# A change to a kernel

A Trainium2 kernel in Tile. Each change is traced through the code before it is run; then its result is given, and at the end why.

## The inputs

From the reference program:

~~~python
kernel_name = 'mk_adaln_attn_ffn_d1_seqx_r4_589c89'
~~~

The reference program's inputs, by name, type and shape:

~~~text
x: float32 [8, 512, 256]
fside_16xSxS_0: float32 [16, 512, 512]
cond_64: float32 [8, 64]
mask_BxS_bk0: bool [8, 512]
L0_cond_g_in: float32 [256]
L0_cond_null_attn_bias: float32 [16]
L0_cond_Wq: float32 [256, 1024]
L0_cond_Wkv: float32 [256, 128]
L0_cond_Wo: float32 [1024, 256]
L0_cond_g_out: float32 [256]
L0_attn_Wq: float32 [256, 256]
L0_attn_bq: float32 [256]
L0_attn_Wdown: float32 [256, 64]
L0_attn_bdown: float32 [64]
L0_attn_Wup: float32 [64, 512]
L0_attn_bup: float32 [512]
L0_attn_Wout: float32 [256, 256]
L0_attn_bout: float32 [256]
L0_cond2_wt: float32 [8, 256]
L0_cond2_wg: float32 [8, 64]
L0_cond2_w_gate: float32 [8, 256, 128]
L0_cond2_w_up: float32 [8, 256, 128]
L0_cond2_w_down: float32 [8, 128, 256]
L0_cond2_sw_gate: float32 [256, 256]
L0_cond2_sw_up: float32 [256, 256]
L0_cond2_sw_down: float32 [256, 256]
L0_ffn_in_proj_w: float32 [768, 256]
L0_ffn_in_proj_b: float32 [768]
L0_ffn_out_proj_w: float32 [256, 256]
L0_ffn_out_proj_b: float32 [256]
L0_ffn_ln1_g: float32 [256]
L0_ffn_ln1_b: float32 [256]
L0_ffn_ln2_g: float32 [256]
L0_ffn_ln2_b: float32 [256]
L0_ffn_w_group: float32 [256, 4]
L0_ffn_b_group: float32 [4]
L0_ffn_w_expert: float32 [4, 256, 2]
L0_ffn_b_expert: float32 [4, 2]
L0_ffn_w1: float32 [8, 256, 512]
L0_ffn_b1: float32 [8, 512]
L0_ffn_w2: float32 [8, 512, 256]
L0_ffn_b2: float32 [8, 256]
~~~

## The kernel

This version passes the check below. Parts that the changes do not touch are left out, as marked.

~~~python
from contextlib import ExitStack
from itertools import chain
import concourse.bass as bass
import concourse.tile as tile
from concourse import mybir
from concourse.masks import make_identity
from concourse._compat import with_exitstack
F32 = mybir.dt.float32
U8 = mybir.dt.uint8
AF = mybir.ActivationFunctionType
ALU = mybir.AluOpType
AX = mybir.AxisListType
PSUM = bass.MemoryType.PSUM
P = 128
B, S, D = 8, 512, 256
NT = S // P
KD = D // P
H = 16
DH = 64
HD = 16
E = 8
F = 512
EPS = 1e-5
MASKED = -1.0e30
@with_exitstack
def tile_adaln_attn_ffn(ctx: ExitStack, tc: tile.TileContext, a: dict, out: bass.AP):
    nc = tc.nc
    def bc(ap, axis, n):
        v = ap.unsqueeze(axis)
        shape = list(v.shape)
        shape[axis] = n
        return v.to_broadcast(shape)
    def copy(k, dst, src):
        if k % 2:
            nc.scalar.copy(dst, src)
        else:
            nc.vector.tensor_copy(dst, src)
    def weave(main, side, n):
        for _ in main:
            for _ in range(n):
                next(side, None)
        for _ in side:
            pass
    keep = ctx.enter_context(tc.tile_pool(name="keep", bufs=1))
    ident = keep.tile([P, P], F32, name="ident", tag="ident")
    make_identity(nc, ident)
    cst = keep.tile([P, 270], F32, name="cst", tag="cst")
# ... lines 48 to 51 left out
    rank8, rank4, rank2 = cst[:, 256:264], cst[:, 264:268], cst[:, 268:270]
    mhalf = keep.tile([P, 4], F32, name="mhalf", tag="mhalf")
    nc.vector.memset(mhalf, -0.5)
    x1 = [keep.tile([P, NT, D], F32, name=f"x1_{b}", tag=f"x1_{b}") for b in range(B)]
    def ln_stats(pool, srcs):
        n = len(srcs)
        mv = pool.tile([P, n, 2], F32, name="ln_mv", tag="ln_mv", bufs=3)
        for t, s in enumerate(srcs):
            st = pool.tile([P, 6], F32, name="ln_st", tag="ln_st", bufs=3)
            nc.vector.bn_stats(st, s)
            nc.vector.bn_aggr(mv[:, t, :], st)
        ve = pool.tile([P, n], F32, name="ln_ve", tag="ln_ve", bufs=3)
        nc.vector.tensor_scalar(ve, mv[:, :, 1], EPS, None, ALU.add)
        rs = pool.tile([P, n], F32, name="ln_rs", tag="ln_rs", bufs=3)
        nc.gpsimd.tensor_tensor(rs, ve, mhalf[:, :n], ALU.pow)
        return mv, rs
    def rows_of(vec, n=P):
        return vec.partition_broadcast(n)
    def cols_of(vec):
        return vec.rearrange("(k p) -> p k", p=P)
    with ExitStack() as ph:
        wp = ph.enter_context(tc.tile_pool(name="a_w", bufs=1, reuse_waits="tile"))
        kvp = ph.enter_context(tc.tile_pool(name="a_kv", bufs=1, reuse_waits="tile"))
        bp_ = ph.enter_context(tc.tile_pool(name="a_bias", bufs=4, reuse_waits="tile"))
        wk = ph.enter_context(tc.tile_pool(name="a_wk", bufs=2, reuse_waits="tile"))
        ps_s = ph.enter_context(tc.tile_pool(name="a_ps_s", bufs=2, space=PSUM))
        ps_t = ph.enter_context(tc.tile_pool(name="a_ps_t", bufs=2, space=PSUM))
        ps_o = ph.enter_context(tc.tile_pool(name="a_ps_o", bufs=2, space=PSUM))
        ps_m = ph.enter_context(tc.tile_pool(name="a_ps_m", bufs=2, space=PSUM))
        def wtile(shape, name):
            return wp.tile(shape, F32, name=name, tag=name)
        def load(name, shape, src, eng=None):
            t = wtile(shape, name)
            (eng or nc.sync).dma_start(t, src)
            return t
        def wload(name, src, cols):
            n = src.shape[0] // P
            return load(name, [P, n, cols], src.rearrange("(k p) n -> p k n", p=P))
        x_pairs = {}
        def load_x(i, bp):
            xp = wk.tile([P, 2, D], F32, name="xp", tag="xp", bufs=3)
            nc.sync.dma_start(
                xp, a["x"][2 * bp : 2 * bp + 2, i * P : (i + 1) * P, :].rearrange("b p c -> p b c")
            )
            x_pairs[i, bp] = xp
        load_x(0, 0)
        with nc.allow_non_contiguous_dma(reason="small vectors by partition"):
# ... lines 99 to 118 left out
        kT = [kvp.tile([65, S], F32, name=f"kT{b}", tag=f"kT{b}") for b in range(B)]
        vs = [kvp.tile([P, NT, DH], F32, name=f"v{b}", tag=f"v{b}") for b in range(B)]
        for b in range(B):
            m8 = wk.tile([65, S], U8, name="m8", tag="m8")
# ... lines 123 to 127 left out
        for k in range(KD):
            pr = wk.tile([P, H, DH], F32, name="wn_pr", tag="prod")
# ... lines 130 to 140 left out
        def load_bias(i):
            tiles = {}
            w = (i + 1) * P
            for g in range(2):
                for j in range(2):
                    bt = bp_.tile([P, 4, S], F32, name="bt", tag="bt")
# ... lines 147 to 159 left out
        def prepare(i, bp):
            xp = x_pairs[i, bp]
            mv, rs = ln_stats(wk, [xp[:, t, :] for t in range(2)])
            xh = wk.tile([P, 2, D], F32, name="xh", tag="xh", bufs=1)
# ... lines 164 to 168 left out
            pt = ps_m.tile([P, KD, 2, P], F32, name="pt_x", tag="m")
# ... lines 170 to 172 left out
            xT = wk.tile([P, KD, 2 * P], F32, name="xT", tag="xT")
# ... lines 174 to 177 left out
            pk = ps_m.tile([DH, 2, P], F32, name="pk", tag="m")
# ... lines 179 to 188 left out
            pv = ps_m.tile([P, 2, DH + H], F32, name="pv", tag="m")
# ... lines 190 to 199 left out
            nsn = wk.tile([P, 2, H], F32, name="nsn", tag="nsn")
# ... lines 201 to 206 left out
        def queries(xT):
            qT = {}
            for g in range(2):
                for j in range(2):
                    qT[g, j] = wk.tile([65, 4, 2 * P], F32, name="qT", tag="qT", bufs=4)
                    nc.gpsimd.memset(qT[g, j][64:65, :, :], 1.0)
                for c in range(2):
                    pq = ps_m.tile([P, 2, 2 * P], F32, name="pq", tag="m")
# ... lines 215 to 229 left out
        def attend(i, b, bl, qT, nsn, bias, oT):
            w = (i + 1) * P
            st = [
                {
                    n: wk.tile([P, 2, 4], F32, name=n, tag=n, bufs=3)
# ... lines 235 to 243 left out
            def scores(g, j):
                ss = rows[g, j] = []
                for h in range(4):
                    pss = ps_s.tile([P, S], F32, name="pss", tag="s")
# ... lines 248 to 254 left out
                    s = wk.tile([P, S], F32, name="s", tag="s", bufs=8)
# ... lines 256 to 278 left out
            def apply(g, j):
                ss = rows.pop((g, j))
                if j == 0:
                    pos[g] = ps_o.tile([P, 4 * P], F32, name="po", tag="o")
                for kt in range(i + 1):
                    pst = ps_t.tile([P, 4, P], F32, name="pst", tag="t")
                    for h in range(4):
                        nc.tensor.transpose(pst[:, h, :], ss[h][:, kt * P : (kt + 1) * P], ident)
                    pT = wk.tile([P, 4 * P], F32, name="pT", tag="pT", bufs=4)
# ... lines 288 to 295 left out
            def normalize(g):
# ... lines 297 to 301 left out
                prt = ps_m.tile([8, P], F32, name="prt", tag="m")
                nc.tensor.transpose(prt, rc.rearrange("p j h -> p (j h)"), ident)
                rT = wk.tile([8, P], F32, name="rT", tag="rT")
                nc.vector.tensor_copy(rT, prt)
                prb = ps_m.tile([P, 4, P], F32, name="prb", tag="m")
# ... lines 307 to 310 left out
                rb = wk.tile([P, 4 * P], F32, name="rb", tag="rb", bufs=1)
# ... lines 312 to 326 left out
        def over_heads(i, b, bl, oT):
            pc = ps_m.tile([P, D], F32, name="pc", tag="m")
# ... lines 329 to 332 left out
            cn = wk.tile([P, D], F32, name="cn", tag="cn", bufs=1)
            nc.vector.tensor_scalar(cn, pc, mv[:, 0, 0:1], rs[:, 0:1], ALU.subtract, ALU.mult)
            pct = ps_m.tile([P, KD, P], F32, name="pct", tag="m")
            for k in range(KD):
                nc.tensor.transpose(pct[:, k, :], cn[:, k * P : (k + 1) * P], ident)
            cT = wk.tile([P, KD, P], F32, name="cT", tag="cT")
# ... lines 339 to 341 left out
            qk = wk.tile([P, 2, H, HD], F32, name="qk", tag="qk")
            v = wk.tile([P, H, HD], F32, name="v_h", tag="v_h")
            pq = ps_m.tile([P, D], F32, name="pq_h", tag="m")
# ... lines 345 to 347 left out
            pl = ps_m.tile([64, P], F32, name="pl", tag="m")
            for k in range(KD):
                nc.tensor.matmul(pl, awd[:, k, :], cT[:, k, :], start=(k == 0), stop=(k == KD - 1))
            lat = wk.tile([64, P], F32, name="lat", tag="lat", bufs=1)
            nc.vector.tensor_scalar(lat, pl, bdown, None, ALU.add)
            pkv = ps_m.tile([P, H, 2, HD], F32, name="pkv", tag="m")
# ... lines 354 to 358 left out
            ra = wk.tile([P, 2 * H, HD], F32, name="ra", tag="ra", bufs=1)
            rb = wk.tile([P, 2 * H, HD], F32, name="rb_h", tag="rb_h", bufs=1)
# ... lines 361 to 371 left out
            at = wk.tile([P, H, H], F32, name="at", tag="at", bufs=1)
            kk = ra[:, H:, :]
            for c in range(4):
                pr = wk.tile([P, 4, H, HD], F32, name="pr", tag="prod")
# ... lines 376 to 379 left out
            hm = wk.tile([P, H], F32, name="hm", tag="hm")
# ... lines 381 to 383 left out
            hs = wk.tile([P, H], F32, name="hs", tag="hs")
# ... lines 385 to 388 left out
            oh = wk.tile([P, H, HD], F32, name="oh", tag="oh")
            vv = v.rearrange("p g d -> p d g")
            for c in range(4):
                pr = wk.tile([P, 4, HD, H], F32, name="pr2", tag="prod")
# ... lines 393 to 398 left out
        def into_x1(i, b, bl):
            oh = results.pop(0)
            poT = ps_m.tile([P, KD, P], F32, name="poT", tag="m")
# ... lines 402 to 404 left out
            ohT = wk.tile([P, KD, P], F32, name="ohT", tag="ohT", bufs=1)
            nc.scalar.copy(ohT, poT)
            px = ps_m.tile([P, D], F32, name="px", tag="m")
# ... lines 408 to 414 left out
        for _ in prepare(*steps[0]):
            pass
        bias = None
        behind = last = iter(())
        for n, (i, bp) in enumerate(steps):
            if bp == 0:
                bias = load_bias(i)
            nxt = steps[n + 1] if n + 1 < len(steps) else None
            if nxt:
                load_x(*nxt)
            xT, nsn = ready.pop((i, bp))
            qT = queries(xT)
            for bl in range(2):
                b = 2 * bp + bl
                if bl and nxt:
                    behind = chain(behind, prepare(*nxt))
                oT = wk.tile([P, 8, P], F32, name="oT", tag="oT", bufs=1)
                weave(attend(i, b, bl, qT, nsn, bias, oT), behind, 2)
                behind = chain(last, over_heads(i, b, bl, oT))
                last = into_x1(i, b, bl)
        for _ in chain(behind, last):
            pass
    mid = ctx.enter_context(tc.tile_pool(name="mid", bufs=1, reuse_waits="tile"))
    x2 = [mid.tile([P, NT, D], F32, name=f"x2_{b}", tag=f"x2_{b}") for b in range(B)]
    def transposed(pool, ps, src, tag, bufs=1):
        dst = pool.tile([P, KD, S], F32, name=tag, tag=tag, bufs=bufs)
        for k in range(KD):
            pt = ps.tile([P, NT, P], F32, name="pt_" + tag, tag="t")
            for t in range(NT):
                nc.tensor.transpose(pt[:, t, :], src[:, t, k * P : (k + 1) * P], ident)
            copy(k, dst[:, k, :], pt.rearrange("p t q -> p (t q)"))
        return dst
    def first_max(pool, src, rank, tag):
        p, n, w = src.shape
        m = pool.tile([p, n], F32, name="fm_m" + tag, tag="fm_m" + tag)
        nc.vector.tensor_reduce(m, src, AX.X, ALU.max)
        oh = pool.tile([p, n, w], F32, name="fm_o" + tag, tag="fm_o" + tag)
        nc.vector.tensor_tensor(oh, src, bc(m, 2, w), ALU.is_equal)
        nc.vector.tensor_tensor(oh, oh, bc(rank, 1, n), ALU.mult)
        r = pool.tile([p, n], F32, name="fm_r" + tag, tag="fm_r" + tag)
        nc.vector.tensor_reduce(r, oh, AX.X, ALU.max)
        nc.vector.tensor_tensor(oh, oh, bc(r, 2, w), ALU.is_equal)
        return oh, m
    with ExitStack() as ph:
        wp = ph.enter_context(tc.tile_pool(name="b_w", bufs=1, reuse_waits="tile"))
        wk = ph.enter_context(tc.tile_pool(name="b_wk", bufs=2, reuse_waits="tile"))
        ps_s = ph.enter_context(tc.tile_pool(name="b_ps_s", bufs=3, space=PSUM))
        ps_t = ph.enter_context(tc.tile_pool(name="b_ps_t", bufs=2, space=PSUM))
        ps_o = ph.enter_context(tc.tile_pool(name="b_ps_o", bufs=1, space=PSUM))
        ps_m = ph.enter_context(tc.tile_pool(name="b_ps_m", bufs=2, space=PSUM))
        def load(name, shape, src, eng=None):
            t = wp.tile(shape, F32, name=name, tag=name)
            (eng or nc.sync).dma_start(t, src)
            return t
        def wload(name, src, cols):
            n = src.shape[0] // P
            return load(name, [P, n, cols], src.rearrange("(k p) n -> p k n", p=P))
        with nc.allow_non_contiguous_dma(reason="small vectors by partition"):
            wtT = wload("wtT", a["wtT"], E)
            wgT = load("wgT", [64, E], a["wgT"], nc.scalar)
# ... lines 475 to 494 left out
        def route(b, xT):
            gb = wk.tile([64, P], F32, name="gb", tag="gb")
            nc.vector.tensor_copy(gb, gT[:, b : b + 1].to_broadcast([64, P]))
            pl = ps_m.tile([P, NT, E], F32, name="pl_r", tag="m")
            for t in range(NT):
                for k in range(KD):
                    nc.tensor.matmul(
                        pl[:, t, :], xT[:, k, t * P : (t + 1) * P], wtT[:, k, :], start=(k == 0), stop=False
                    )
                nc.tensor.matmul(pl[:, t, :], gb, wgT, start=False, stop=True)
            m = wk.tile([P, NT], F32, name="r_m", tag="r_m")
            nc.vector.tensor_reduce(m, pl, AX.X, ALU.max)
            sc = wk.tile([P, NT, E], F32, name="r_sc", tag="r_sc")
            nc.vector.tensor_tensor(sc, pl, bc(m, 2, E), ALU.subtract)
            nc.scalar.activation(sc, sc, AF.Exp, scale=0.5)
            nc.vector.tensor_reduce(m, sc, AX.X, ALU.add)
            nc.vector.reciprocal(m, m)
            nc.vector.tensor_tensor(sc, sc, bc(m, 2, E), ALU.mult)
            o1, m1 = first_max(wk, sc, rank8, "1")
            s2 = wk.tile([P, NT, E], F32, name="r_s2", tag="r_s2")
            nc.vector.scalar_tensor_tensor(s2, o1, -2.0, sc, ALU.mult, ALU.add)
            o2, m2 = first_max(wk, s2, rank8, "2")
            den = wk.tile([P, NT], F32, name="r_den", tag="r_den")
            nc.vector.tensor_tensor(den, m1, m2, ALU.add)
            nc.vector.tensor_scalar(den, den, 1e-20, None, ALU.add)
            nc.vector.reciprocal(den, den)
            nc.vector.tensor_tensor(m1, m1, den, ALU.mult)
            nc.vector.tensor_tensor(m2, m2, den, ALU.mult)
            nc.vector.tensor_tensor(o1, o1, bc(m1, 2, E), ALU.mult)
            nc.vector.tensor_tensor(o2, o2, bc(m2, 2, E), ALU.mult)
            nc.vector.tensor_tensor(o1, o1, o2, ALU.add)
            return o1
        def gated(xT, wg_, wu_):
            pg = ps_m.tile([P, S], F32, name="pg", tag="m")
            for k in range(KD):
                nc.tensor.matmul(pg, wg_[:, k, :], xT[:, k, :], start=(k == 0), stop=(k == KD - 1))
            hh = wk.tile([P, S], F32, name="hh", tag="hh", bufs=3)
            nc.scalar.mul(hh, pg, 0.01)
            nc.vector.tensor_tensor(hh, hh, pg, ALU.max)
            pu = ps_m.tile([P, S], F32, name="pu", tag="m")
            for k in range(KD):
                nc.tensor.matmul(pu, wu_[:, k, :], xT[:, k, :], start=(k == 0), stop=(k == KD - 1))
            nc.vector.tensor_tensor(hh, hh, pu, ALU.mult)
            return hh
        def experts(b, y):
            xT = transposed(wk, ps_t, x1[b], "x1T")
            cw = route(b, xT)
            hs = [gated(xT, swg[:, :, c * P : (c + 1) * P], swu[:, :, c * P : (c + 1) * P]) for c in range(2)]
            for u in range(2):
                pd = ps_m.tile([P, 2, D], F32, name="pd", tag="m")
                for t in range(2):
                    q = (2 * u + t) * P
                    for c in range(2):
                        nc.tensor.matmul(
                            pd[:, t, :], hs[c][:, q : q + P], swd[:, c, :], start=(c == 0), stop=(c == 1)
                        )
                nc.scalar.copy(y[:, 2 * u : 2 * u + 2, :], pd)
            yield
            for e in range(E):
                h = gated(xT, wge[e], wue[e])
                for u in range(2):
                    pd = ps_m.tile([P, 2, D], F32, name="pd", tag="m")
                    for t in range(2):
                        q = (2 * u + t) * P
                        nc.tensor.matmul(pd[:, t, :], h[:, q : q + P], wde[e], start=True, stop=True)
                    for t in range(2):
                        yt = y[:, 2 * u + t, :]
                        nc.vector.scalar_tensor_tensor(
                            yt, pd[:, t, :], cw[:, 2 * u + t, e : e + 1], yt, ALU.mult, ALU.add
                        )
                yield
        def self_attention(b, y):
            yT = transposed(wk, ps_t, y, "yT")
            v = wk.tile([P, NT, H * 32], F32, name="v_s", tag="v_s", bufs=1)
            for t in range(NT):
                pv = ps_m.tile([P, 512], F32, name="pv_s", tag="m")
# ... lines 571 to 576 left out
            for g in range(4):
                gs = slice(g * P, (g + 1) * P)
                pq = ps_m.tile([P, S], F32, name="pq_s", tag="m")
                for k in range(KD):
                    nc.tensor.matmul(pq, wqp[:, k, gs], yT[:, k, :], start=(k == 0), stop=(k == KD - 1))
                q = wk.tile([P, S], F32, name="q_s", tag="q_s")
                nc.vector.tensor_scalar(q, pq, bqp[:, g : g + 1], HD**-0.5, ALU.add, ALU.mult)
                pk = ps_m.tile([P, S], F32, name="pk_s", tag="m")
                for k in range(KD):
                    nc.tensor.matmul(pk, wkp[:, k, gs], yT[:, k, :], start=(k == 0), stop=(k == KD - 1))
                kk = wk.tile([P, S], F32, name="k_s", tag="k_s")
                nc.scalar.activation(kk, pk, AF.Identity, bias=bkp[:, g : g + 1])
                po = ps_o.tile([P, S], F32, name="po_s", tag="o")
                for pair in range(2):
                    pT = [
                        wk.tile([P, NT, S], F32, name="pT_s", tag="pT_s", bufs=4) for _ in range(2)
                    ]
                    for t in range(NT):
                        nm = wk.tile([P, 2], F32, name="nm", tag="nm", bufs=4)
                        for u in range(2):
                            r = slice((2 * pair + u) * 32, (2 * pair + u) * 32 + 32)
                            pss = ps_s.tile([P, S], F32, name="pss", tag="s")
# ... lines 599 to 602 left out
                            s = wk.tile([P, S], F32, name="s_s", tag="s_s", bufs=4)
                            nc.scalar.activation(s, pss, AF.Exp, bias=nm[:, u : u + 1])
                            pst = ps_t.tile([P, NT, P], F32, name="pst", tag="t")
# ... lines 606 to 619 left out
                oT = wk.tile([P, S], F32, name="oT_s", tag="oT_s", bufs=4)
                nc.scalar.copy(oT, po)
                prs = ps_m.tile([P, S], F32, name="prs", tag="m")
                nc.tensor.matmul(prs, selb, oT, start=True, stop=True)
                rs = wk.tile([P, S], F32, name="rs_s", tag="rs_s", bufs=1)
                nc.vector.reciprocal(rs, prs)
                nc.gpsimd.tensor_tensor(oT, oT, rs, ALU.mult)
                oTs.append(oT)
                yield
            for t in range(NT):
                px = ps_m.tile([P, D], F32, name="px_s", tag="m")
# ... lines 631 to 633 left out
                nc.vector.tensor_tensor(yt, px, yt, ALU.add)
                nc.gpsimd.tensor_tensor(yt, yt, bo_bc, ALU.add)
            mv, rs = ln_stats(wk, [y[:, t, :] for t in range(NT)])
            for t in range(NT):
                z = x2[b][:, t, :]
                nc.vector.tensor_scalar(
                    z, y[:, t, :], mv[:, t, 0:1], rs[:, t : t + 1], ALU.subtract, ALU.mult
                )
                nc.gpsimd.tensor_tensor(z, z, g1_bc, ALU.mult)
                nc.gpsimd.tensor_tensor(z, z, b1_bc, ALU.add)
        def mixed(b):
            if b == B:
                return None, iter(())
            y = wk.tile([P, NT, D], F32, name="y", tag="y")
            return y, experts(b, y)
        y, steps = mixed(0)
        for _ in steps:
# ... lines 651 to 655 left out
    with ExitStack() as ph:
        wp = ph.enter_context(tc.tile_pool(name="c_w", bufs=1, reuse_waits="tile"))
        wk = ph.enter_context(tc.tile_pool(name="c_wk", bufs=2, reuse_waits="tile"))
        ps_t = ph.enter_context(tc.tile_pool(name="c_ps_t", bufs=2, space=PSUM))
        ps_h = ph.enter_context(tc.tile_pool(name="c_ps_h", bufs=3, space=PSUM))
        ps_y = ph.enter_context(tc.tile_pool(name="c_ps_y", bufs=3, space=PSUM))
        def load(name, shape, src, eng=None):
            t = wp.tile(shape, F32, name=name, tag=name)
            (eng or nc.sync).dma_start(t, src)
            return t
        with nc.allow_non_contiguous_dma(reason="small vectors by partition"):
            wr = load("wr", [P, KD, 12], a["w_route"].rearrange("(k p) n -> p k n", p=P))
            b1c = load("b1c", [P, 4 * E], a["b1"].rearrange("e (c p) -> p (e c)", p=P), nc.scalar)
        br_bc = load("br_bc", [P, 12], rows_of(a["b_route"]), nc.scalar)
        b2r = load("b2r", [E, D], a["b2"], nc.scalar)
        g2_bc = load("g2_bc", [P, D], rows_of(a["ln2_g"]), nc.scalar)
        b2_bc = load("b2_bc", [P, D], rows_of(a["ln2_b"]), nc.scalar)
        w1, w2 = [], []
        for e in range(E):
            w1.append(load(f"w1_{e}", [P, KD, F], a["w1"][e].rearrange("(k p) f -> p k f", p=P)))
            w2.append(load(f"w2_{e}", [P, 4, D], a["w2"][e].rearrange("(c p) d -> p c d", p=P)))
        def route2(xT):
            pl = ps_t.tile([P, NT, 12], F32, name="pl_g", tag="t")
            for t in range(NT):
                for k in range(KD):
                    nc.tensor.matmul(
                        pl[:, t, :], xT[:, k, t * P : (t + 1) * P], wr[:, k, :], start=(k == 0), stop=(k == KD - 1)
                    )
            gl = wk.tile([P, NT, 4], F32, name="gl", tag="gl")
            nc.vector.tensor_tensor(gl, pl[:, :, 0:4], bc(br_bc[:, 0:4], 1, NT), ALU.add)
            el = wk.tile([P, NT * 4, 2], F32, name="el", tag="el")
            nc.vector.tensor_tensor(
                el.rearrange("p (t g) e -> p t (g e)", t=NT), pl[:, :, 4:12], bc(br_bc[:, 4:12], 1, NT), ALU.add
            )
            def best(l, rank, tag):
                p, n, w = l.shape
                m = wk.tile([p, n], F32, name="b_m" + tag, tag="b_m" + tag)
                nc.vector.tensor_reduce(m, l, AX.X, ALU.max)
                nc.vector.tensor_tensor(l, l, bc(m, 2, w), ALU.subtract)
                nc.scalar.activation(l, l, AF.Exp)
                nc.vector.tensor_reduce(m, l, AX.X, ALU.add)
                nc.vector.reciprocal(m, m)
                nc.vector.tensor_tensor(l, l, bc(m, 2, w), ALU.mult)
                return first_max(wk, l, rank, tag)
            og, pg = best(gl, rank4, "g")
            oe, pe = best(el, rank2, "e")
            nc.vector.tensor_tensor(og, og, bc(pg, 2, 4), ALU.mult)
            ogf = og.rearrange("p t g -> p (t g)")
            nc.vector.tensor_tensor(pe, pe, ogf, ALU.mult)
            nc.vector.tensor_tensor(oe, oe, bc(pe, 2, 2), ALU.mult)
            return oe.rearrange("p (t g) e -> p t (g e)", t=NT)
        def finish(b):
            xT = transposed(wk, ps_t, x2[b], "x2T", bufs=2)
            cw = route2(xT)
            pcT = ps_t.tile([E, NT, P], F32, name="pcT", tag="t")
            for t in range(NT):
                nc.tensor.transpose(pcT[:, t, :], cw[:, t, :], ident)
            cwT = wk.tile([E, NT, P], F32, name="cwT", tag="cwT")
            nc.vector.tensor_copy(cwT, pcT)
            acc = wk.tile([P, NT, D], F32, name="acc", tag="acc")
            for u in range(2):
                py = ps_y.tile([P, 2, D], F32, name="py", tag="y")
                for t in range(2):
                    nc.tensor.matmul(py[:, t, :], cwT[:, 2 * u + t, :], b2r, start=True, stop=True)
                nc.vector.tensor_tensor(
                    acc[:, 2 * u : 2 * u + 2, :], py, x2[b][:, 2 * u : 2 * u + 2, :], ALU.add
                )
            for e in range(E):
                h = wk.tile([P, 4, S], F32, name="h_e", tag="h_e", bufs=3)
                for c in range(4):
                    ph_ = ps_h.tile([P, S], F32, name="ph", tag="h")
                    for k in range(KD):
                        nc.tensor.matmul(
                            ph_, w1[e][:, k, c * P : (c + 1) * P], xT[:, k, :], start=(k == 0), stop=(k == KD - 1)
                        )
                    bcol = b1c[:, 4 * e + c : 4 * e + c + 1]
                    if c % 2:
                        nc.vector.tensor_scalar(h[:, c, :], ph_, bcol, 0.0, ALU.add, ALU.max)
                    else:
                        nc.scalar.activation(h[:, c, :], ph_, AF.Relu, bias=bcol)
                for u in range(2):
                    py = ps_y.tile([P, 2, D], F32, name="py", tag="y")
                    for t in range(2):
                        q = (2 * u + t) * P
                        for c in range(4):
                            nc.tensor.matmul(
                                py[:, t, :], h[:, c, q : q + P], w2[e][:, c, :], start=(c == 0), stop=(c == 3)
                            )
                    for t in range(2):
                        at_ = acc[:, 2 * u + t, :]
                        nc.vector.scalar_tensor_tensor(
                            at_, py[:, t, :], cw[:, 2 * u + t, e : e + 1], at_, ALU.mult, ALU.add
                        )
            mv, rs = ln_stats(wk, [acc[:, t, :] for t in range(NT)])
            for t in range(NT):
                z = acc[:, t, :]
                nc.vector.tensor_scalar(z, z, mv[:, t, 0:1], rs[:, t : t + 1], ALU.subtract, ALU.mult)
                nc.gpsimd.tensor_tensor(z, z, g2_bc, ALU.mult)
                nc.gpsimd.tensor_tensor(z, z, b2_bc, ALU.add)
                nc.gpsimd.tensor_tensor(z, z, x1[b][:, t, :], ALU.add)
            nc.sync.dma_start(out[b].rearrange("(t p) c -> p t c", p=P), acc)
        for b in range(B):
            finish(b)
def _arrays(i):
    import numpy as np
    f = {k: np.asarray(v) for k, v in i.items()}
    def heads32(w):
        p = np.zeros((w.shape[0], H, 32), w.dtype)
        p[:, :, :HD] = w.reshape(w.shape[0], H, HD)
        return p.reshape(w.shape[0], H * 32)
    wi, bi = f["L0_ffn_in_proj_w"], f["L0_ffn_in_proj_b"]
    o = {
# ... lines 768 to 835 left out
def kernel(**inputs):
# ... lines 837 to 842 left out
    for name, v in _arrays(inputs).items():
        arrays[f"in_{name}_dram"] = v
        args[name] = nc.dram_tensor(
            f"in_{name}_dram", v.shape, mybir.dt.from_np(v.dtype), kind="ExternalInput"
        ).ap()
    out = nc.dram_tensor("out_0_dram", (B, S, D), F32, kind="ExternalOutput").ap()
# ... lines 849 to 853 left out
~~~

## The check

Each version is built for the chip and then run in the instruction-level simulator with its race detector on. The run must end, and the outputs must be finite and agree with the reference within bounds. A version can fail by a data race, a semaphore race, a deadlock, NaN or inf, wrong values, a read of memory that it has not written, or a refusal by the build. The simulator fills memory that was never written with NaN and refuses most reads of bytes that still belong to an earlier tile. Tile gives a tile its slot at its first write; tiles of one tag take their slots in the order in which the code first writes them, while other ready work may be reordered; a deadlock over slots is found when the kernel is built.

## Change 1, to the kernel above

~~~diff
--- before.py
+++ after.py
@@ -7,6 +7,7 @@
 from concourse._compat import with_exitstack
 F32 = mybir.dt.float32
 U8 = mybir.dt.uint8
+I32 = mybir.dt.int32
 AF = mybir.ActivationFunctionType
 ALU = mybir.AluOpType
 AX = mybir.AxisListType
@@ -22,6 +23,10 @@
 F = 512
 EPS = 1e-5
 MASKED = -1.0e30
+TILE_BITS = 8
+TILE = 1 << TILE_BITS
+TILES = (B * S - E) // TILE + E
+ROW = 2 * D + 16
 @with_exitstack
 def tile_adaln_attn_ffn(ctx: ExitStack, tc: tile.TileContext, a: dict, out: bass.AP):
     nc = tc.nc
@@ -435,11 +440,37 @@
         for _ in chain(behind, last):
             pass
     mid = ctx.enter_context(tc.tile_pool(name="mid", bufs=1, reuse_waits="tile"))
-    x2 = [mid.tile([P, NT, D], F32, name=f"x2_{b}", tag=f"x2_{b}") for b in range(B)]
-    def transposed(pool, ps, src, tag, bufs=1):
+    dram = ctx.enter_context(tc.tile_pool(name="dram", bufs=1, space=bass.MemoryType.DRAM))
+    places = E * B * S + TILES * TILE
+    ids_d = dram.tile([places, 1], I32, name="ids", tag="ids")
+    none = mid.tile([P, places // P], I32, name="none", tag="none")
+    nc.gpsimd.memset(none, B * S)
+    nc.sync.dma_start(ids_d.rearrange("(p n) o -> p (n o)", p=P), none)
+    rows_d = dram.tile([B * S, ROW], F32, name="rows", tag="rows")
+    w_chosen = mid.tile([P, KD, 12], F32, name="wr", tag="wr")
+    with nc.allow_non_contiguous_dma(reason="narrow rows"):
+        nc.sync.dma_start(w_chosen, a["w_route"].rearrange("(k p) n -> p k n", p=P))
+    br_bc = mid.tile([P, 12], F32, name="br_bc", tag="br_bc")
+    nc.scalar.dma_start(br_bc, rows_of(a["b_route"]))
+    before = mid.tile([P, P], F32, name="before", tag="before")
+    nc.gpsimd.memset(before, 1.0)
+    nc.gpsimd.affine_select(
+        out=before, in_=before, pattern=[[1, P]], compare_op=ALU.is_gt, fill=0.0, base=0, channel_multiplier=-1
+    )
+    every = mid.tile([P, P], F32, name="every", tag="every")
+    nc.gpsimd.memset(every, 1.0)
+    token_id = mid.tile([P, B, NT], I32, name="token_id", tag="token_id")
+    nc.gpsimd.iota(token_id, pattern=[[P, B * NT]], base=0, channel_multiplier=1)
+    e_base = mid.tile([P, E], F32, name="e_base", tag="e_base")
+    nc.gpsimd.iota(
+        e_base, pattern=[[B * S, E]], base=0, channel_multiplier=0, allow_small_or_imprecise_dtypes=True
+    )
+    sofar = mid.tile([P, NT + 1, E], F32, name="sofar", tag="sofar")
+    nc.gpsimd.memset(sofar, 0.0)
+    def transposed(pool, ps, src, tag, bufs=1, ps_tag="t"):
         dst = pool.tile([P, KD, S], F32, name=tag, tag=tag, bufs=bufs)
         for k in range(KD):
-            pt = ps.tile([P, NT, P], F32, name="pt_" + tag, tag="t")
+            pt = ps.tile([P, NT, P], F32, name="pt_" + tag, tag=ps_tag)
             for t in range(NT):
                 nc.tensor.transpose(pt[:, t, :], src[:, t, k * P : (k + 1) * P], ident)
             copy(k, dst[:, k, :], pt.rearrange("p t q -> p (t q)"))
@@ -455,6 +486,71 @@
         nc.vector.tensor_reduce(r, oh, AX.X, ALU.max)
         nc.vector.tensor_tensor(oh, oh, bc(r, 2, w), ALU.is_equal)
         return oh, m
+    def choose(wk, ps, tag, xT):
+        pl = ps.tile([P, NT, 12], F32, name="pl_g", tag=tag)
+        for t in range(NT):
+            for k in range(KD):
+                nc.tensor.matmul(
+                    pl[:, t, :], xT[:, k, t * P : (t + 1) * P], w_chosen[:, k, :], start=(k == 0), stop=(k == KD - 1)
+                )
+        gl = wk.tile([P, NT, 4], F32, name="gl", tag="gl", bufs=1)
+        nc.vector.tensor_tensor(gl, pl[:, :, 0:4], bc(br_bc[:, 0:4], 1, NT), ALU.add)
+        el = wk.tile([P, NT * 4, 2], F32, name="el", tag="el", bufs=1)
+        nc.vector.tensor_tensor(
+            el.rearrange("p (t g) e -> p t (g e)", t=NT), pl[:, :, 4:12], bc(br_bc[:, 4:12], 1, NT), ALU.add
+        )
+        def best(l, rank, tag):
+            p, n, w = l.shape
+            m = wk.tile([p, n], F32, name="b_m" + tag, tag="b_m" + tag, bufs=1)
+            nc.vector.tensor_reduce(m, l, AX.X, ALU.max)
+            nc.vector.tensor_tensor(l, l, bc(m, 2, w), ALU.subtract)
+            nc.scalar.activation(l, l, AF.Exp)
+            nc.vector.tensor_reduce(m, l, AX.X, ALU.add)
+            nc.vector.reciprocal(m, m)
+            nc.vector.tensor_tensor(l, l, bc(m, 2, w), ALU.mult)
+            return first_max(wk, l, rank, tag)
+        og, pg = best(gl, rank4, "g")
+        oe, pe = best(el, rank2, "e")
+        ogf = og.rearrange("p t g -> p (t g)")
+        nc.vector.tensor_tensor(oe, oe, bc(ogf, 2, 2), ALU.mult)
+        nc.vector.tensor_tensor(pe, pe, ogf, ALU.mult)
+        pw = wk.tile([P, NT], F32, name="pw", tag="pw", bufs=1)
+        nc.vector.tensor_reduce(pw, pe.rearrange("p (t g) -> p t g", g=4), AX.X, ALU.add)
+        nc.vector.tensor_tensor(pw, pw, pg, ALU.mult)
+        return oe.rearrange("p (t g) e -> p t (g e)", t=NT), pw
+    def alone(dma, key, why):
+        tc.declare_no_dep(dma.ins, group=key, reason=why)
+        tc.add_to_no_dep_group(key, dma.ins)
+    def hand_on_to(wk, ps, tag, b, xr):
+        for t in range(NT):
+            nc.scalar.copy(xr[:, t, D : 2 * D], x1[b][:, t, :])
+        oe, pw = choose(wk, ps, tag, transposed(wk, ps, xr[:, :, 0:D], "x2T", ps_tag=tag))
+        nc.gpsimd.memset(xr[:, :, 2 * D + 1 :], 0.0)
+        nc.vector.tensor_copy(xr[:, :, 2 * D], pw)
+        nc.sync.dma_start(rows_d[b * S : (b + 1) * S, :].rearrange("(t p) c -> p t c", p=P), xr)
+        for t in range(NT):
+            nc.vector.tensor_tensor(sofar[:, t + 1, :], sofar[:, t, :], oe[:, t, :], ALU.add)
+        pr = ps.tile([P, NT, E], F32, name="pr_r", tag=tag)
+        nc.tensor.matmul(pr, before, oe, start=True, stop=False)
+        nc.tensor.matmul(pr, every, sofar[:, 0:NT, :], start=False, stop=True)
+        place = wk.tile([P, NT, E], F32, name="place", tag="place", bufs=1)
+        nc.vector.tensor_tensor(place, pr, bc(e_base, 1, NT), ALU.add)
+        nc.vector.tensor_tensor(place, place, oe, ALU.mult)
+        pf = wk.tile([P, NT], F32, name="pf", tag="pf", bufs=1)
+        nc.vector.tensor_reduce(pf, place, AX.X, ALU.add)
+        pi = wk.tile([P, NT], I32, name="pi", tag="pi")
+        nc.vector.tensor_copy(pi, pf)
+        nc.vector.tensor_copy(sofar[:, 0, :], sofar[:, NT, :])
+        for t in range(NT):
+            sc = nc.gpsimd.indirect_dma_start(
+                out=ids_d,
+                out_offset=bass.IndirectOffsetOnAxis(ap=pi[:, t : t + 1], axis=0),
+                in_=token_id[:, b, t : t + 1],
+                in_offset=None,
+                bounds_check=E * B * S - 1,
+                oob_is_err=False,
+            )
+            alone(sc, "ids", "no two tokens have one place")
     with ExitStack() as ph:
         wp = ph.enter_context(tc.tile_pool(name="b_w", bufs=1, reuse_waits="tile"))
         wk = ph.enter_context(tc.tile_pool(name="b_wk", bufs=2, reuse_waits="tile"))
@@ -536,6 +632,8 @@
                 nc.tensor.matmul(pu, wu_[:, k, :], xT[:, k, :], start=(k == 0), stop=(k == KD - 1))
             nc.vector.tensor_tensor(hh, hh, pu, ALU.mult)
             return hh
+        def hand_on(b, xr):
+            hand_on_to(wk, ps_m, "m", b, xr)
         def experts(b, y):
             xT = transposed(wk, ps_t, x1[b], "x1T")
             cw = route(b, xT)
@@ -634,13 +732,15 @@
                 nc.vector.tensor_tensor(yt, px, yt, ALU.add)
                 nc.gpsimd.tensor_tensor(yt, yt, bo_bc, ALU.add)
             mv, rs = ln_stats(wk, [y[:, t, :] for t in range(NT)])
+            xr = wk.tile([P, NT, ROW], F32, name="xr", tag="xr")
             for t in range(NT):
-                z = x2[b][:, t, :]
+                z = xr[:, t, 0:D]
                 nc.vector.tensor_scalar(
                     z, y[:, t, :], mv[:, t, 0:1], rs[:, t : t + 1], ALU.subtract, ALU.mult
                 )
                 nc.gpsimd.tensor_tensor(z, z, g1_bc, ALU.mult)
                 nc.gpsimd.tensor_tensor(z, z, b1_bc, ALU.add)
+            hand_on(b, xr)
         def mixed(b):
             if b == B:
                 return None, iter(())
@@ -657,105 +757,163 @@
         wp = ph.enter_context(tc.tile_pool(name="c_w", bufs=1, reuse_waits="tile"))
         wk = ph.enter_context(tc.tile_pool(name="c_wk", bufs=2, reuse_waits="tile"))
         ps_t = ph.enter_context(tc.tile_pool(name="c_ps_t", bufs=2, space=PSUM))
-        ps_h = ph.enter_context(tc.tile_pool(name="c_ps_h", bufs=3, space=PSUM))
-        ps_y = ph.enter_context(tc.tile_pool(name="c_ps_y", bufs=3, space=PSUM))
-        def load(name, shape, src, eng=None):
-            t = wp.tile(shape, F32, name=name, tag=name)
-            (eng or nc.sync).dma_start(t, src)
+        ps_h = ph.enter_context(tc.tile_pool(name="c_ps_h", bufs=4, space=PSUM))
+        ps_y = ph.enter_context(tc.tile_pool(name="c_ps_y", bufs=2, space=PSUM))
+        b1c = wp.tile([P, E, 4], F32, name="b1c", tag="b1c")
+        with nc.allow_non_contiguous_dma(reason="small vectors by partition"):
+            nc.scalar.dma_start(b1c, a["b1"].rearrange("e (c p) -> p e c", p=P))
+        g2_bc = wp.tile([P, D], F32, name="g2_bc", tag="g2_bc")
+        nc.scalar.dma_start(g2_bc, rows_of(a["ln2_g"]))
+        b2_bc = wp.tile([P, D], F32, name="b2_bc", tag="b2_bc")
+        nc.scalar.dma_start(b2_bc, rows_of(a["ln2_b"]))
+        def small(shape, name, dtype=F32):
+            return wp.tile(shape, dtype, name=name, tag=name)
+        def numbers(name, pattern, shape, cm=0):
+            t = small(shape, name)
+            nc.gpsimd.iota(
+                t, pattern=pattern, base=0, channel_multiplier=cm, allow_small_or_imprecise_dtypes=True
+            )
             return t
-        with nc.allow_non_contiguous_dma(reason="small vectors by partition"):
-            wr = load("wr", [P, KD, 12], a["w_route"].rearrange("(k p) n -> p k n", p=P))
-            b1c = load("b1c", [P, 4 * E], a["b1"].rearrange("e (c p) -> p (e c)", p=P), nc.scalar)
-        br_bc = load("br_bc", [P, 12], rows_of(a["b_route"]), nc.scalar)
-        b2r = load("b2r", [E, D], a["b2"], nc.scalar)
-        g2_bc = load("g2_bc", [P, D], rows_of(a["ln2_g"]), nc.scalar)
-        b2_bc = load("b2_bc", [P, D], rows_of(a["ln2_b"]), nc.scalar)
-        w1, w2 = [], []
-        for e in range(E):
-            w1.append(load(f"w1_{e}", [P, KD, F], a["w1"][e].rearrange("(k p) f -> p k f", p=P)))
-            w2.append(load(f"w2_{e}", [P, 4, D], a["w2"][e].rearrange("(c p) d -> p c d", p=P)))
-        def route2(xT):
-            pl = ps_t.tile([P, NT, 12], F32, name="pl_g", tag="t")
-            for t in range(NT):
+        xgs = [small([P, TILE // P, ROW], f"xg{u}") for u in range(4)]
+        for t in xgs:
+            nc.gpsimd.memset(t, 0.0)
+        tile_no = numbers("tile_no", [[1, TILES]], [P, TILES])
+        e_no = numbers("e_no", [[1, E]], [P, E])
+        pn = ps_t.tile([P, E], F32, name="pn", tag="t")
+        nc.tensor.matmul(pn, every, sofar[:, 0, :], start=True, stop=True)
+        count = small([P, E], "count")
+        nc.vector.tensor_copy(count, pn)
+        n_i = small([P, E], "n_i", I32)
+        nc.vector.tensor_scalar(n_i, count, float(TILE - 1), None, ALU.add)
+        nc.vector.tensor_scalar(n_i, n_i, TILE_BITS, None, ALU.arith_shift_right)
+        n_t = small([P, E], "n_t")
+        nc.vector.tensor_copy(n_t, n_i)
+        end_t = small([P, E], "end_t")
+        ones8 = every[:, 0:E]
+        nc.vector.tensor_tensor_scan(end_t, ones8, n_t, 0.0, ALU.mult, ALU.add)
+        past = small([P, TILES, E], "past")
+        nc.vector.tensor_tensor(past, bc(end_t, 1, TILES), bc(tile_no, 2, E), ALU.is_le)
+        t_e = small([P, TILES], "t_e")
+        nc.vector.tensor_reduce(t_e, past, AX.X, ALU.add)
+        nc.vector.tensor_scalar(t_e, t_e, float(E - 1), None, ALU.min)
+        is_e = past
+        nc.vector.tensor_tensor(is_e, bc(e_no, 1, TILES), bc(t_e, 2, E), ALU.is_equal)
+        lead = small([P, E], "lead")
+        nc.vector.tensor_tensor(lead, end_t, n_t, ALU.subtract)
+        nc.vector.tensor_scalar(lead, lead, float(TILE), None, ALU.mult)
+        first = small([P, E], "first")
+        nc.vector.tensor_tensor(first, e_base, lead, ALU.subtract)
+        def of_tile(v, name):
+            m = wk.tile([P, TILES, E], F32, name="of_t", tag="of_t")
+            nc.vector.tensor_tensor(m, is_e, bc(v, 1, TILES), ALU.mult)
+            t = small([P, TILES], name)
+            nc.vector.tensor_reduce(t, m, AX.X, ALU.add)
+            return t
+        t_start = of_tile(first, "t_start")
+        nc.vector.scalar_tensor_tensor(t_start, tile_no, float(TILE), t_start, ALU.mult, ALU.add)
+        steer = small([P, 2, TILES], "steer", I32)
+        nc.vector.tensor_copy(steer[:, 0, :], t_e)
+        nc.vector.tensor_copy(steer[:, 1, :], t_start)
+        U = TILE // P
+        out_f = out.rearrange("b s c -> (b s) c")
+        tiles = {}
+        def fetch(j):
+            e = nc.sync.value_load(steer[0:1, 0, j : j + 1], min_val=0, max_val=E - 1)
+            r0 = nc.sync.value_load(steer[0:1, 1, j : j + 1], min_val=0, max_val=places - TILE)
+            ids = wk.tile([P, U], I32, name="ids_j", tag="ids_j", bufs=6)
+            with nc.allow_non_contiguous_dma(reason="a number for each row"):
+                nc.sync.dma_start(ids, ids_d[bass.ds(r0, TILE), :].rearrange("(u p) o -> p (u o)", p=P))
+            xg = xgs[j % len(xgs)]
+            for u in range(U):
+                nc.gpsimd.indirect_dma_start(
+                    out=xg[:, u, :],
+                    out_offset=None,
+                    in_=rows_d,
+                    in_offset=bass.IndirectOffsetOnAxis(ap=ids[:, u : u + 1], axis=0),
+                    bounds_check=B * S - 1,
+                    oob_is_err=False,
+                )
+            w1 = wk.tile([P, KD, F], F32, name="w1", tag="w1", bufs=3)
+            nc.sync.dma_start(w1, a["w1"][bass.ds(e, 1)].rearrange("e (k p) f -> p (e k) f", p=P))
+            w2 = wk.tile([P, 4, D], F32, name="w2", tag="w2", bufs=3)
+            nc.sync.dma_start(w2, a["w2"][bass.ds(e, 1)].rearrange("e (c p) d -> p (e c) d", p=P))
+            b2 = wk.tile([P, D], F32, name="b2", tag="b2", bufs=3)
+            nc.sync.dma_start(b2, a["b2"][bass.ds(e, 1), :].rearrange("e d -> (e d)").partition_broadcast(P))
+            bsel = wk.tile([P, 4, E], F32, name="bsel", tag="bsel", bufs=3)
+            nc.vector.tensor_tensor(
+                bsel, b1c.rearrange("p e c -> p c e"), bc(is_e[:, j, :], 1, 4), ALU.mult
+            )
+            b1 = wk.tile([P, 4], F32, name="b1", tag="b1", bufs=3)
+            nc.vector.tensor_reduce(b1, bsel, AX.X, ALU.add)
+            tiles[j] = ids, xg, w1, w2, b2, b1
+        xTs, hs = {}, {}
+        def turn(j):
+            xg = tiles[j][1]
+            xT = xTs[j] = wk.tile([P, KD, TILE], F32, name="xTj", tag="xTj", bufs=2)
+            pt = ps_t.tile([P, KD, U, P], F32, name="pt_j", tag="t")
+            for k in range(KD):
+                for u in range(U):
+                    nc.tensor.transpose(pt[:, k, u, :], xg[:, u, k * P : (k + 1) * P], ident)
+            copy(j, xT.rearrange("p k q -> p (k q)"), pt.rearrange("p k u q -> p (k u q)"))
+        def widen(j):
+            _, _, w1, _, _, b1 = tiles[j]
+            xT = xTs.pop(j)
+            h = hs[j] = wk.tile([P, 4, TILE], F32, name="h_e", tag="h_e", bufs=3)
+            for c in range(4):
+                ph_ = ps_h.tile([P, TILE], F32, name="ph", tag="h")
                 for k in range(KD):
                     nc.tensor.matmul(
-                        pl[:, t, :], xT[:, k, t * P : (t + 1) * P], wr[:, k, :], start=(k == 0), stop=(k == KD - 1)
+                        ph_, w1[:, k, c * P : (c + 1) * P], xT[:, k, :], start=(k == 0), stop=(k == KD - 1)
                     )
-            gl = wk.tile([P, NT, 4], F32, name="gl", tag="gl")
-            nc.vector.tensor_tensor(gl, pl[:, :, 0:4], bc(br_bc[:, 0:4], 1, NT), ALU.add)
-            el = wk.tile([P, NT * 4, 2], F32, name="el", tag="el")
-            nc.vector.tensor_tensor(
-                el.rearrange("p (t g) e -> p t (g e)", t=NT), pl[:, :, 4:12], bc(br_bc[:, 4:12], 1, NT), ALU.add
-            )
-            def best(l, rank, tag):
-                p, n, w = l.shape
-                m = wk.tile([p, n], F32, name="b_m" + tag, tag="b_m" + tag)
-                nc.vector.tensor_reduce(m, l, AX.X, ALU.max)
-                nc.vector.tensor_tensor(l, l, bc(m, 2, w), ALU.subtract)
-                nc.scalar.activation(l, l, AF.Exp)
-                nc.vector.tensor_reduce(m, l, AX.X, ALU.add)
-                nc.vector.reciprocal(m, m)
-                nc.vector.tensor_tensor(l, l, bc(m, 2, w), ALU.mult)
-                return first_max(wk, l, rank, tag)
-            og, pg = best(gl, rank4, "g")
-            oe, pe = best(el, rank2, "e")
-            nc.vector.tensor_tensor(og, og, bc(pg, 2, 4), ALU.mult)
-            ogf = og.rearrange("p t g -> p (t g)")
-            nc.vector.tensor_tensor(pe, pe, ogf, ALU.mult)
-            nc.vector.tensor_tensor(oe, oe, bc(pe, 2, 2), ALU.mult)
-            return oe.rearrange("p (t g) e -> p t (g e)", t=NT)
-        def finish(b):
-            xT = transposed(wk, ps_t, x2[b], "x2T", bufs=2)
-            cw = route2(xT)
-            pcT = ps_t.tile([E, NT, P], F32, name="pcT", tag="t")
-            for t in range(NT):
-                nc.tensor.transpose(pcT[:, t, :], cw[:, t, :], ident)
-            cwT = wk.tile([E, NT, P], F32, name="cwT", tag="cwT")
-            nc.vector.tensor_copy(cwT, pcT)
-            acc = wk.tile([P, NT, D], F32, name="acc", tag="acc")
-            for u in range(2):
-                py = ps_y.tile([P, 2, D], F32, name="py", tag="y")
-                for t in range(2):
-                    nc.tensor.matmul(py[:, t, :], cwT[:, 2 * u + t, :], b2r, start=True, stop=True)
-                nc.vector.tensor_tensor(
-                    acc[:, 2 * u : 2 * u + 2, :], py, x2[b][:, 2 * u : 2 * u + 2, :], ALU.add
+                if c % 2:
+                    nc.vector.tensor_scalar(h[:, c, :], ph_, b1[:, c : c + 1], 0.0, ALU.add, ALU.max)
+                else:
+                    nc.scalar.activation(h[:, c, :], ph_, AF.Relu, bias=b1[:, c : c + 1])
+        def close(j):
+            ids, xg, _, w2, b2, _ = tiles.pop(j)
+            h = hs.pop(j)
+            py = ps_y.tile([P, U, D], F32, name="py", tag="y")
+            for u in range(U):
+                for c in range(4):
+                    nc.tensor.matmul(
+                        py[:, u, :], h[:, c, u * P : (u + 1) * P], w2[:, c, :], start=(c == 0), stop=(c == 3)
+                    )
+            z = wk.tile([P, U, D], F32, name="z", tag="z", bufs=3)
+            nc.vector.tensor_tensor(z, py, bc(b2, 1, U), ALU.add)
+            for u in range(U):
+                nc.vector.scalar_tensor_tensor(
+                    z[:, u, :], z[:, u, :], xg[:, u, 2 * D : 2 * D + 1], xg[:, u, 0:D], ALU.mult, ALU.add
                 )
-            for e in range(E):
-                h = wk.tile([P, 4, S], F32, name="h_e", tag="h_e", bufs=3)
-                for c in range(4):
-                    ph_ = ps_h.tile([P, S], F32, name="ph", tag="h")
-                    for k in range(KD):
-                        nc.tensor.matmul(
-                            ph_, w1[e][:, k, c * P : (c + 1) * P], xT[:, k, :], start=(k == 0), stop=(k == KD - 1)
-                        )
-                    bcol = b1c[:, 4 * e + c : 4 * e + c + 1]
-                    if c % 2:
-                        nc.vector.tensor_scalar(h[:, c, :], ph_, bcol, 0.0, ALU.add, ALU.max)
-                    else:
-                        nc.scalar.activation(h[:, c, :], ph_, AF.Relu, bias=bcol)
-                for u in range(2):
-                    py = ps_y.tile([P, 2, D], F32, name="py", tag="y")
-                    for t in range(2):
-                        q = (2 * u + t) * P
-                        for c in range(4):
-                            nc.tensor.matmul(
-                                py[:, t, :], h[:, c, q : q + P], w2[e][:, c, :], start=(c == 0), stop=(c == 3)
-                            )
-                    for t in range(2):
-                        at_ = acc[:, 2 * u + t, :]
-                        nc.vector.scalar_tensor_tensor(
-                            at_, py[:, t, :], cw[:, 2 * u + t, e : e + 1], at_, ALU.mult, ALU.add
-                        )
-            mv, rs = ln_stats(wk, [acc[:, t, :] for t in range(NT)])
-            for t in range(NT):
-                z = acc[:, t, :]
-                nc.vector.tensor_scalar(z, z, mv[:, t, 0:1], rs[:, t : t + 1], ALU.subtract, ALU.mult)
-                nc.gpsimd.tensor_tensor(z, z, g2_bc, ALU.mult)
-                nc.gpsimd.tensor_tensor(z, z, b2_bc, ALU.add)
-                nc.gpsimd.tensor_tensor(z, z, x1[b][:, t, :], ALU.add)
-            nc.sync.dma_start(out[b].rearrange("(t p) c -> p t c", p=P), acc)
-        for b in range(B):
-            finish(b)
+            mv, rs = ln_stats(wk, [z[:, u, :] for u in range(U)])
+            for u in range(U):
+                nc.vector.tensor_scalar(
+                    z[:, u, :], z[:, u, :], mv[:, u, 0:1], rs[:, u : u + 1], ALU.subtract, ALU.mult
+                )
+            nc.gpsimd.tensor_tensor(z, z, bc(g2_bc, 1, U), ALU.mult)
+            nc.gpsimd.tensor_tensor(z, z, bc(b2_bc, 1, U), ALU.add)
+            nc.gpsimd.tensor_tensor(z, z, xg[:, :, D : 2 * D], ALU.add)
+            for u in range(U):
+                sc = nc.gpsimd.indirect_dma_start(
+                    out=out_f,
+                    out_offset=bass.IndirectOffsetOnAxis(ap=ids[:, u : u + 1], axis=0),
+                    in_=z[:, u, :],
+                    in_offset=None,
+                    bounds_check=B * S - 1,
+                    oob_is_err=False,
+                )
+                alone(sc, "out", "each token is in one tile")
+        for j in range(2):
+            fetch(j)
+        turn(0)
+        for j in range(TILES):
+            if j + 2 < TILES:
+                fetch(j + 2)
+            widen(j)
+            if j + 1 < TILES:
+                turn(j + 1)
+            if j:
+                close(j - 1)
+        close(TILES - 1)
 def _arrays(i):
     import numpy as np
     f = {k: np.asarray(v) for k, v in i.items()}
~~~

### Trace

1. The diff, hunk by hunk.
- Constants: `I32`, `TILE = 256`, `TILES = (4096 - 8) // 256 + 8 = 15 + 8 = 23`, `ROW = 528`.
- `mid` pool: `x2` goes. DRAM tiles `ids_d` [places, 1] with `places = 32768 + 5888 = 38656`, and `rows_d` [4096, 528]. SBUF tiles `none` [128, 302], `w_chosen`, `br_bc`, `before`, `every`, `token_id`, `e_base`, `sofar`. `transposed` gains `ps_tag`.
- New `choose`, `alone`, `hand_on_to`: routing moves into phase b on PSUM tag "m"; `xr` is stored to `rows_d`, token numbers are scattered into `ids_d`.
- `hand_on`, and `xr` (tag "xr", 2 slots) replaces `x2[b]` in `self_attention`.
- Phase c: PSUM slots 2 + 4 + 2; tile table `steer`; `fetch`, `turn`, `widen`, `close` over 23 tiles; four persistent `xgs`; scatter into `out_f`.

2. Is `xr` whole before its store? Columns 0:256 come from the layer norm, 256:512 from `x1[b]`, 512 from `pw`, 513:528 from the memset. `choose` reads only 0:256 through `transposed`. Every column has a writer. The weight `pw` = sum over g of `pe * ogf`, times `pg`, equals the old `pe * (og * pg)` at the chosen group, and `oe` is now a pure one-hot.

3. Places. `before[p, q]` keeps 1 where `q - p > 0`, so the first matmul gives the count of earlier partitions with expert e in tile t. The second adds the column sums of `sofar[:, t, :]`, which holds all earlier tiles and batches. `pr` has 32 columns in one bank, with `start=True` on the first matmul only. The copy `sofar[:, 0, :] <- sofar[:, NT, :]` comes after the matmul's read in the trace, and Tile tracks that. The place is `e * 4096 + rank`, at most 32767, exact in fp32 and distinct per token. `token_id = p + 128 * (4b + t)` is the row number in `rows_d`. The scatters' no-dependency claim holds among themselves.

4. PSUM and tags. Phase c uses 2 + 4 + 2 = 8 banks; `pt` is 2·2·128·4 = 2048 bytes and `py` 2·256·4 = 2048 bytes, one bank each. In phase b the new "m" tiles (`pt_x2T`, `pl_g`, `pr_r`) are each read straight after being written, so none holds a slot across a yield. The `py[:, u, :]` groups run one after another: the second `start` clears bits only after the first group has finished.

5. Space. `mid` loses 8 × 4096 = 32768 bytes per partition and gains about 3 KiB. Phase b gains `xr` 2 × 8448 = 16896 and `x2T` 4096 plus small tiles, less than was freed. `mid` opens after phase a closes. Phase c drops 64 KiB of resident weights for about 24 KiB of slots plus 4 × 4224 for `xgs`. No overflow follows.

6. Tile table. `n_i = count + 255` holds whole numbers below 2^24, then `>> 8`. Whether a shift with a Python integer on an int32 tile is accepted by the builder, the Trainium skill does not say. The sum of `n_t` is at most (4096 + 8·255) // 256 = 23. For tile j of expert e, `t_start = e·4096 + (j − start_e)·256`. Spare tiles take e = 7 and land past its count, where `ids_d` holds 4096. The largest start is 28672 + 22·256 = 34304, below `places - TILE` = 38400. A part-filled tile stays within its expert's 4096 places. Index 4096 exceeds `bounds_check=B * S - 1` and is skipped on gather and scatter; skipped rows of `xg` keep memset zeros or earlier finite rows.

7. Slots in the loop. The trace order is `fetch(0)`, `fetch(1)`, `turn(0)`; then j=0: `fetch(2)`, `widen(0)`, `turn(1)`; j=1: `fetch(3)`, `widen(1)`, `turn(2)`, `close(0)`; j=2: `fetch(4)`, `widen(2)`, `turn(3)`, `close(1)`.
Is `xg` overwritten early? `fetch(j + 2)` writes `xgs[(j + 2) % 4]`, last used by tile j − 2, whose `close` ran in trip j − 1. At j=2, `xgs[0]` is rewritten after `close(0)`; at j=20, `fetch(22)` writes `xgs[2]` after `close(18)` in trip 19. Four buffers suffice. `ids` has 6 slots for 4 live tiles. `w1` tile 3 needs tile 0's slot, freed by `widen(0)` in trip 0.

8. Do `w2` and `b2` have enough slots? At j=1, `fetch(3)` is traced with tiles 0, 1, 2 unreleased and `bufs=3`: `w2` and `b2` of tile 0 are read only in `close(0)`, later in the same trip. The slot is given at the first write, so the two loads wait for `close(0)`. Does `close(0)` need anything behind them? It needs `h` of tile 0 (from `widen(0)`), `xg`, `w2`, `b2`, `ids` of tile 0, a "y" bank, a "z" slot and `ln_stats` tiles. None comes from the fourth loads. `widen(1)` and `turn(2)` use data from `fetch(1)` and `fetch(2)`, already issued. The only later sync-queue work is `fetch(4)`, which `close(0)` does not need; its scatters go through GpSimd. The same holds at every trip up to j=20. `bsel` and `b1`: tile 3's `b1` takes tile 0's slot, released by `widen(0)`. The loads stall, but no cycle forms.

9. Ordering on DRAM. `none` fills `ids_d` by a sync DMA, and the scatters write it from GpSimd. `alone` declares no dependency against group "ids", whose members are only instructions passed to `add_to_no_dep_group`; the fill is not added, so the lines leave its write-after-write edge in place. The reads of `ids_d` in `fetch` are not in the group either, and follow all 32 scatters in the trace, so each is a tracked read-after-write. The Trainium skill, "DMA: Bandwidth & Descriptors", states that a shared queue does not order two DMAs and only a completion wait does, so these edges are what carries the order. The gathers from `rows_d` carry no exemption. The `out_f` scatters name each token once.

10. Engines and names. GpSimd operands (`z`, `xg`, `before`, `every`) are all SBUF. `tensor_tensor(z, py, ...)` and `tensor_tensor(place, pr, ...)` take one PSUM input each. `is_e = past` is overwritten after the reduce has read it. `w_chosen` and `br_bc` are written in `mid` before phase b; whether lines 475 to 494 define a `br_bc` is left out. The driver of `self_attention`, lines 651 to 655, is partly left out. `fetch` makes 46 `value_load` calls on the sync engine; the register budget for them the Trainium skill does not say.

11. Weighing. No fault follows from the printed lines: indices stay in range, every read has a writer, and the three-slot tags stall without a cycle. The riskiest new accesses are the `ids_d` scatters under `alone` and the reuse of `xgs`; the first is closed by the group holding only scatters with distinct places, the second by `xg = xgs[j % len(xgs)]` with four buffers. The remaining risk lies in build acceptance of the new instructions and registers. The forecast is a pass.

Verdict before the run: it passes the check (chance of passing: 64 in 100).

### Result

The version passed the check. It also gave the right result on a Trainium2 chip.

## Why change 1 passed

A near version read memory that it had not written, or went out of bounds:

~~~text
RuntimeError: Attempt to read data for sbuf tensor xr_12700 (id: 2532) accessed memory that's potentially conflicting with
  - pT_10953 (line 292, id: 2271)
~~~

From that version to this one (the hunks that bear on the fault; 8 others are left out):

~~~diff
--- before.py
+++ after.py
@@ -27,5 +27,5 @@
 TILE = 1 << TILE_BITS
 TILES = (B * S - E) // TILE + E
-ROW = 2 * D + 4
+ROW = 2 * D + 16
 @with_exitstack
 def tile_adaln_attn_ffn(ctx: ExitStack, tc: tile.TileContext, a: dict, out: bass.AP):
@@ -521,6 +526,7 @@
             nc.scalar.copy(xr[:, t, D : 2 * D], x1[b][:, t, :])
         oe, pw = choose(wk, ps, tag, transposed(wk, ps, xr[:, :, 0:D], "x2T", ps_tag=tag))
+        nc.gpsimd.memset(xr[:, :, 2 * D + 1 :], 0.0)
         nc.vector.tensor_copy(xr[:, :, 2 * D], pw)
-        nc.vector.tensor_copy(xr[:, :, 2 * D + 1].bitcast(I32), token_id[:, b, :])
+        nc.sync.dma_start(rows_d[b * S : (b + 1) * S, :].rearrange("(t p) c -> p t c", p=P), xr)
         for t in range(NT):
             nc.vector.tensor_tensor(sofar[:, t + 1, :], sofar[:, t, :], oe[:, t, :], ALU.add)
@@ -538,12 +544,12 @@
         for t in range(NT):
             sc = nc.gpsimd.indirect_dma_start(
-                out=rows_d,
+                out=ids_d,
                 out_offset=bass.IndirectOffsetOnAxis(ap=pi[:, t : t + 1], axis=0),
-                in_=xr[:, t, :],
+                in_=token_id[:, b, t : t + 1],
                 in_offset=None,
                 bounds_check=E * B * S - 1,
                 oob_is_err=False,
             )
-            alone(sc, "rows", "no two tokens have one place")
+            alone(sc, "ids", "no two tokens have one place")
     with ExitStack() as ph:
         wp = ph.enter_context(tc.tile_pool(name="b_w", bufs=1, reuse_waits="tile"))
~~~

The place most likely to break is the whole-row read of `xr`. With `ROW = 2 * D + 16` a row has 528 columns, and the store into `rows_d` reads all of them. The layer norm writes 0:256, the `x1[b]` copy 256:512 and `pw` column 512. `nc.gpsimd.memset(xr[:, :, 2 * D + 1 :], 0.0)` writes the last 15, 513:528, before the store.

The near version had `ROW = 2 * D + 4`, 516 columns, and no memset. Its copy of `token_id` filled column 513, so 514 and 515 had no writer, while the scatter read `in_=xr[:, t, :]` in full. The message names `xr_12700` against `pT_10953`, the `pT` tile of `apply` in the first phase, whose pool had closed and whose bytes `xr` took over. It does not name the reading instruction; the scatter is the likely one, since `transposed` reads only `xr[:, :, 0:D]`.

The rule comes from the check and the message, not from a skill page: most reads of bytes that still belong to an earlier tile are refused. Whether two stale padding columns would have changed an output on the chip is not run. The passing version was also right on a chip.

The trace in hindsight. Step 2 decided it: "513:528 from the memset". Step 11 ranked the `ids_d` scatters and `xgs` reuse as riskiest and left this read out.

One false phrase, in step 8: "The only later sync-queue work is `fetch(4)`". It is `fetch(4)` through `fetch(22)`; `close(0)` needs none of them, so the conclusion stands. The counts hold: 23 tiles, 38656 places, 8448 bytes per `xr` slot, 46 `value_load` calls.

Step 3 assumed the meaning of `affine_select`, step 9 that of `declare_no_dep`, and step 10 noted left-out lines. The pass settles the integer shift, the register budget and the three-slot `w2` and `b2` tags.

To carry over. When a change packs several fields into one padded row and a DMA moves the whole row, list a writer for every column, padding included, under that tile's name before the DMA.
